# A change to a kernel

A Trainium2 kernel in raw Bass. Each change is traced through the code before it is run; then its result is given, and at the end why.

## The inputs

From the reference program:

~~~python
kernel_name = 'mk_vit_tower_cls_d1_tok_img256_r4_f965d7'
~~~

The reference program's inputs, by name, type and shape:

~~~text
x: float32 [32, 64, 64, 3]
cls_tok: float32 [1, 1, 64]
L0_tok_fc0_w: float32 [3, 32]
L0_tok_fc0_b: float32 [32]
L0_tok_sw0: float32 [32, 32, 20, 20]
L0_tok_cw0: float32 [32, 32]
L0_tok_cb0: float32 [32]
L0_tok_sw1: float32 [32, 32, 20, 20]
L0_tok_cw1: float32 [32, 32]
L0_tok_cb1: float32 [32]
L0_tok_sw2: float32 [32, 32, 20, 20]
L0_tok_cw2: float32 [32, 32]
L0_tok_cb2: float32 [32]
L0_tok_sw3: float32 [32, 32, 20, 20]
L0_tok_cw3: float32 [32, 32]
L0_tok_cb3: float32 [32]
L0_tok_fc1_w: float32 [32, 64]
L0_tok_fc1_b: float32 [64]
L0_tok_fc2_w: float32 [64, 1]
L0_tok_fc2_b: float32 [1]
L0_attn_w_qkv: float32 [64, 192]
L0_attn_b_qkv: float32 [192]
L0_attn_w_proj: float32 [64, 64]
L0_attn_b_proj: float32 [64]
L0_ffn_gate_w: float32 [64, 64]
L0_ffn_lattice_weights: float32 [64, 64, 64]
L0_ffn_out_w: float32 [64, 64]
L0_ffn_out_b: float32 [64]
L0_ffn_ln_g: float32 [64]
L0_ffn_ln_b: float32 [64]
~~~

## The kernel

This version passes the check below. Parts that the changes do not touch are left out, as marked.

~~~python
from contextlib import ExitStack
import concourse.bass as bass
from concourse import mybir
NIMG, GRID, CH, MODES, LAYERS = 32, 64, 32, 20, 4
FC = 64
RI = 2
B4 = 4
NG = 4
GIMG = B4 * NG
PASSES = NIMG // GIMG
PIX = GRID * GRID
BANK = 512
KYG = MODES // B4
KXD = MODES // B4
MIXB = KYG * KXD
# ... lines 16 to 32 left out
TOK = GRID + 1
HEADS, HD = 8, 8
EXPERTS, TOPK = 64, 6
RADIUS = 32
EH = EXPERTS // 2
EPS = 1e-5
NT = NIMG * TOK
BC = 4
NC = NIMG // BC
CT = BC * TOK
NZ = 5
ZT = NT // NZ
VH = HD + 1
LW = EXPERTS + 2
SENTINEL = -3.0e38
LB = 8
LK = NIMG // LB
PAIRS = EXPERTS // 2
PROJECT_AT = [(k + 2) * PAIRS + 8 + 2 * i for k in range(LK - 1) for i in range(LB // BC)]
ADD_AT = [n + 2 for n in PROJECT_AT]
CENTRE_AT = [(k + 2) * PAIRS + 14 for k in range(LK - 1)]
# ... lines 54 to 59 stand in the diff
CONST_LOADS = 8
F32, BF16 = mybir.dt.float32, mybir.dt.bfloat16
ALU = mybir.AluOpType
ACT = mybir.ActivationFunctionType
AX = mybir.AxisListType
class Count:
    def __init__(self, sem, per_turn, unit=1, credit=0):
        self.sem, self.stride, self.unit, self.credit = sem, per_turn * unit, unit, credit
class Steps:
    def __init__(self, eng):
        self.eng, self.turn = eng, 0
    def wait(self, count, done):
        value = self.turn * count.stride + done * count.unit + count.credit
# ... lines 73 to 76 left out
def vit_kernel(nc, coords_w, coords_c, expand0, fc0_t, tables, spec_w, fc1_w, fc1_b, fc2_w, fc2_b,
# ... lines 78 to 81 left out
    with ctx:
        def sb(name, shape, dt=F32):
            return ctx.enter_context(nc.sbuf_tensor(name, shape, dt))
        def sem(name):
            return ctx.enter_context(nc.semaphore(name))
        X = sb("X", [128, NG, B4, 4, 4, GRID])
        XC = sb("XC", [128, GIMG, 2, GRID])
        WORK = sb("WORK", [128, 2 * 5120])
        SPEC = sb("SPEC", [128, KYG, MODES, RI * GIMG])
        SW = sb("SW", [128, RING, B4, MODES * CH])
        MIXED = sb("MIXED", [128, MIXB * 128])
        S0 = sb("S0", [128, NOCT * SPW])
        work, spec_mem = WORK[:], SPEC[:].rearrange("p a b c -> p (a b c)")
        pieces = [SW[:, i] for i in range(RING)]
        XP = work[:, 0:4096].rearrange("p (s h u c v) -> p s h u c v", s=4, h=2, c=CH, v=2)
        Z = [work[:, at:at + 1024].rearrange("p (y c v) -> p y c v", c=CH, v=2) for at in (8192, 9216, 6144, 7168)]
        COORDS = work[:, 8192:10240].rearrange("p (s h u c v) -> p s h u c v", s=NOCT, h=2, c=CH, v=2)
        ZC = work[:, 0:2048].rearrange("p (s y c v) -> p s y c v", s=NOCT, c=CH, v=2)
        G = work[:, 0:8192].rearrange("p (s b h o v) -> p s b h o v", s=2, b=B4, o=CH, v=2)
        MODE = [m.rearrange("p (y k o) -> p y k o", y=2, o=2 * CH)
                for m in (work[:, 8192:8192 + 2 * MODES * CH], spec_mem[:, 0:2 * MODES * CH])]
        FH = work[:, 4096:8192].rearrange("p (r n) -> p r n", n=BANK)
        HO = work[:, 8192:10240].rearrange("p (a b) -> p a b", a=4)
        DW = sb("DW", [128, 2, 2 * Q])
        EW = sb("EW", [128, 3 * GRID])
        ident = sb("ident", [128, 128])
# ... lines 108 to 118 left out
        GATE, WO, OB = sb("GATE", [GRID, EXPERTS]), sb("WO", [128, GRID]), sb("OB", [TOK, GRID])
# ... lines 120 to 123 left out
        T1 = work[:, 0:5120].rearrange("p (s a b) -> p s a b", s=2, a=KOUT)
        TR = work[:, 5120:10240].rearrange("p (r a b c) -> p r a b c", r=2, a=B4, b=MODES)
        PSALL = ctx.enter_context(nc.psum_tensor("PSALL", [128, 8, BANK], F32))
        PS = [PSALL[:, i, :] for i in range(8)]
# ... lines 128 to 148 left out
        ho_out = Count(sem("hidden_stored"), NG, unit=128)
        arena = X[:].rearrange("p g b q c w -> p (g b q c w)")
        H = arena[0:TOK, 0:2048].rearrange("p (b d) -> p b d", b=NIMG)
        Y = arena[0:TOK, 2048:6144].rearrange("p (b t d) -> p b t d", b=NIMG, t=2)
        TMP = arena[0:TOK, 6144:8192].rearrange("p (b d) -> p b d", b=NIMG)
        YT = arena[:, 8192:8192 + NT]
        QTW = arena[:, 10272:10272 + NT + 128]
        QT = QTW[0:GRID, 0:NT]
        KT = arena[0:GRID, 12352:12352 + NT]
# ... lines 158 to 160 left out
        modes_mem = TR.rearrange("p r a b c -> p (r a b c)")
        sw_mem = SW[:].rearrange("p a b c -> p (a b c)")
        KMZ = sw_mem[:, 8320:8320 + 2 * HEADS * CT].rearrange("p (r h t) -> p r h t", r=2, h=HEADS)
        KM = KMZ[0:GRID]
        HT = HEADS * TOK
        PR = sw_mem[0:TOK, 0:4 * HT].rearrange("p (r h t) -> p r h t", r=4, h=HEADS)
        PTZ = sw_mem[:, 4 * HT:6 * HT].rearrange("p (r h t) -> p r h t", r=2, h=HEADS)
# ... lines 168 to 177 stand in the diff
        REST = [sw_mem[:, at:at + NT] for at in (6 * HT + 1024, 6 * HT + 1024 + NT)]
        WE = spec_mem[:, 0:EXPERTS // 2 * GRID].rearrange("p (e d) -> p e d", d=GRID)
        SEL = sw_mem[:, 6 * HT:6 * HT + 1024].bitcast(BF16).rearrange("p (e n) -> p e n", n=128)
        SQ = T1[0:TOK].rearrange("p s a b -> p (s a b)")[:, 0:NIMG * GRID].rearrange("p (b d) -> p b d", b=NIMG)
        M8 = spec_mem[0:TOK, 2560:2560 + NIMG * 8].rearrange("p (b e) -> p b e", b=NIMG)
# ... lines 183 to 185 left out
        st = sb("st", [TOK, 4, NIMG])
# ... lines 187 to 190 left out
        we_in, sel_ready, zeros_set = sem("expert_weights_loaded"), sem("selector_ready"), sem("part_zeros_set")
        nv_full, nv_ready, em_ready, nw_ready = sem("outside_full"), sem("outside_ready"), sem("exp_max_ready"), sem("outside_weighed")
        ones_set = sem("ones_set")
        high_ready, rest_ready, mid_ready, lo_ready = sem("high_ready"), sem("rest_ready"), sem("middle_ready"), sem("low_ready")
        dve_step = sem("dve_step")
        var_ready, dev_ready = sem("variance_ready"), sem("deviation_ready")
        centred, squared, y_ready = sem("centred"), sem("squared"), sem("layernorm_ready")
        hb_ready, hl_ready, ob_ready = sem("residual_and_bias_ready"), sem("residual_and_shift_ready"), sem("output_bias_ready")
        sum_ready, mean_ready, square_sum_ready = sem("sums_ready"), sem("means_ready"), sem("square_sums_ready")
        inverse_ready, half_ready = sem("inverse_deviations_ready"), sem("first_half_normalized")
        chosen, weighed, ln_ready, scaled = sem("chosen"), sem("chosen_weighed"), sem("last_layernorm_ready"), sem("last_scaled")
        yt_full, yt_ready = sem("yt_full"), sem("yt_ready")
# ... lines 203 to 205 left out
        km_ready, s_full, s_ready = sem("masked_keys_ready"), sem("scores_full"), sem("scores_ready")
        max_ready, sub_ready, exp_ready = sem("max_ready"), sem("shifted_ready"), sem("exp_ready")
        pt_full, pt_ready = sem("pt_full"), sem("pt_ready")
        o_full, o_ready = sem("o_full"), sem("o_ready")
        ot_full, ot_ready = sem("ot_full"), sem("ot_ready")
        pj_full, pj_ready = sem("projected_full"), sem("projected_ready")
# ... lines 212 to 217 stand in the diff
        out_ready, last_ready, out_stored = sem("out_ready"), sem("last_chunk_ready"), sem("out_stored")
        SPR = [PSALL[:, 2 * i:2 * i + 2, 0:4 * TOK] for i in range(2)]
        PTP = PSALL[:, 4:6, 0:4 * TOK]
        def straight(eng, d, x):
            at = 64 * x + RI * B4 * d
            eng.dma_start(MODE[0][at:at + RI * B4].rearrange("p y k o -> p y (k o)"),
                          MIXED[NG * x:128:2 * NG, d * MODES * CH:(d + 1) * MODES * CH]
                          ).then_inc(straight_in.sem, 16)
        def tail_sync(sp):
            sp.dma_start(H[1:TOK, NIMG - B4:], hidden_tokens[:, NIMG - B4:]).then_inc(last_h_in, 16)
            sp.dma_start(WE, w_expert).then_inc(we_in, 16)
            for k in range(LK):
                a = slice(k * LB, (k + 1) * LB)
# ... lines 231 to 234 left out
                sp.dma_start(out.rearrange("b t d -> t b d")[:, a], TMP[:, a]).then_inc(out_stored, 16)
            sp.wait_ge(out_stored, 16 * LK)
        def tail_tensor(pe):
            pe.wait_ge(tail_w, 16 * TAIL_LOADS)
            pe.wait_ge(wide_zeroed, 1)
            def transposes(c, src, width, dst, full):
                for i in range(BC):
                    m = pe.transpose(dst[0:width, i * TOK:(i + 1) * TOK], src(c * BC + i), ident[0:TOK, 0:TOK])
                m.then_inc(full, 1)
            def qkv(c):
                pe.wait_ge(yt_ready, c + 1)
                x = YT[:, c * CT:(c + 1) * CT]
                if c:
                    pe.wait_ge(q_ready, c)
                pe.matmul(PS[2][:, 0:CT], WQKVZ[:, 0:2 * GRID], x, start=True, stop=True).then_inc(q_full, 1)
                if c:
                    pe.wait_ge(k_ready, c)
                pe.matmul(PS[3][:, 0:CT], WQKVZ[:, GRID:3 * GRID], x, start=True, stop=True).then_inc(k_full, 1)
                if c:
                    pe.wait_ge(v_ready, c)
                for i in range(BC):
                    b = c * BC + i
                    m = pe.matmul(PS[4][0:TOK, i * GRID:(i + 1) * GRID], YT[0:GRID, b * TOK:(b + 1) * TOK],
# ... lines 258 to 265 left out
            for i in range(6):
                pe.matmul(PS[7], ident[:], TABLES[:, :, 0:128], start=True, stop=True)
            for c in range(NC + 2):
                if c < NC:
                    pe.wait_ge(y_ready, c * BC // LB + 1)
                    if c >= 2:
                        pe.wait_ge(yt_ready, c - 1)
                    transposes(c, lambda b: Y[:, b, 0, :], GRID, PS[c % 2], yt_full)
                if 1 <= c <= NC:
# ... lines 275 to 277 left out
            def scores(b):
                if b == 0:
                    pe.wait_ge(q_ready, NC)
                    pe.wait_ge(k_ready, NC)
                    pe.wait_ge(v_ready, NC)
                    pe.wait_ge(yt_ready, NC)
                    pe.wait_ge(nv_ready, NC)
# ... lines 285 to 290 left out
                if b >= 2:
                    pe.wait_ge(s_ready, b - 1)
# ... lines 293 to 297 left out
            def turn_probs(b):
# ... lines 299 to 301 left out
                for h in range(HEADS):
                    m = pe.transpose(PTP[0:TOK, h // 4, h % 4 * TOK:(h % 4 + 1) * TOK], PR[:, b % 4, h, :],
                                     ident[0:TOK, 0:TOK])
                m.then_inc(pt_full, 1)
            def values(b):
                pe.wait_ge(pt_ready, b + 1)
                if b % BC == 0 and b:
                    pe.wait_ge(o_ready, b // BC)
# ... lines 310 to 314 left out
            def turn_attended(c):
                pe.wait_ge(o_ready, c + 1)
                if c:
                    pe.wait_ge(pj_ready, c)
                transposes(c, lambda b: O[:, b, :], GRID, PS[7], ot_full)
            def project(c):
                pe.wait_ge(ot_ready, c + 1)
                for i in range(BC):
# ... lines 323 to 361 stand in the diff
            pe.wait_ge(zeros_set, 2)
            def broadcast(n):
                z, ep = n // PAIRS, n % PAIRS
                if ep == 0:
                    pe.wait_ge(lo_ready, 2 * -(-(z + 1) * ZT // CT))
                if n >= 4 and n % 2 == 0:
                    pe.wait_ge(zx_ready, n // 2 - 1)
                m = pe.matmul(PS[n % 4][:, 0:ZT], SEL[:, ep % (EH // 2), :], PARTS3[2 * ep // EH][:, z * ZT:(z + 1) * ZT],
# ... lines 370 to 381 left out
            def output_projection(c):
                pe.wait_ge(lt_ready, -(-(c + 1) * CT // ZT))
                if c == 0:
                    pe.wait_ge(rest_ready, 2 * NC)
# ... lines 386 to 400 left out
            for c in range(len(PROJECT_AT), NC):
                output_projection(c)
        def tail_scalar(act):
            act.wait_ge(tail_w, 16 * TAIL_LOADS)
            def feature_rows(c, rows, done):
                act.wait_ge(yt_full, done + c + 1)
                nc.scalar.copy(YT[0:rows, c * CT:(c + 1) * CT], PS[c % 2][0:rows, 0:CT]).then_inc(yt_ready, 1)
            def deviation(n, k):
                a = slice(k * LB, (k + 1) * LB)
                act.wait_ge(var_ready, n * LK + k + 1)
                nc.scalar.activation(st[:, 2, a], st[:, 1, a], ACT.Sqrt).then_inc(dev_ready, 1)
            def mask_keys(c, heads):
                for h in heads:
                    nc.scalar.activation(KM[:, c % 2, h, :], KT[:, c * CT:(c + 1) * CT], ACT.Copy,
# ... lines 415 to 417 left out
            feature_rows(0, GRID, 0)
            for c in range(NC):
# ... lines 420 to 424 left out
                if c + 1 < NC:
                    feature_rows(c + 1, GRID, 0)
                act.wait_ge(q_full, c + 1)
                nc.scalar.activation(QT[:, c * CT:(c + 1) * CT], PS[2][0:GRID, 0:CT], ACT.Identity, bias=BQK[:, 0:1]
                                     ).then_inc(q_ready, 1)
                act.wait_ge(k_full, c + 1)
                nc.scalar.activation(KT[:, c * CT:(c + 1) * CT], PS[3][0:GRID, 0:CT], ACT.Identity, bias=BQK[:, 1:2]
                                     ).then_inc(k_ready, 1)
                if c:
# ... lines 434 to 440 stand in the diff
                        act.wait_ge(s_full, c * BC)
                    mask_keys(c + 1, range(2 * r, 2 * r + 2))
                if 1 <= i <= NIMG:
                    b = i - 1
                    act.wait_ge(sub_ready, b + 1)
                    nc.scalar.activation(PR[:, b % 4], PR[:, b % 4], ACT.Exp).then_inc(exp_ready, 1)
                    if b % BC == BC - 1:
                        a = slice(b - BC + 1, b + 1)
                        nc.scalar.activation(emx[:, a], smx[:, a], ACT.Exp, scale=-1.0).then_inc(em_ready, 1)
                if i >= LAG and i - LAG < NIMG:
                    b = i - LAG
                    act.wait_ge(pt_full, b + 1)
                    if b >= 2:
                        act.wait_ge(o_full, b - 1)
# ... lines 455 to 494 stand in the diff
                act.wait_ge(zx_used, (z + 1) * PAIRS // 2)
                nc.scalar.copy(LT[:, z * ZT:(z + 1) * ZT], PS[4 + z % 2][:, 0:ZT]).then_inc(lt_ready, 1)
            deviation(2, LK - 1)
        def outside_sums_out(act, c):
            act.wait_ge(nv_full, c + 1)
            nc.scalar.copy(NV[:, c * BC:(c + 1) * BC, :], PS[5 + c % 2][0:TOK, 0:BC * GRID].rearrange("p (b d) -> p b d", b=BC)
                           ).then_inc(nv_ready, 1)
        def turn_out(act, c):
            act.wait_ge(ot_full, c + 1)
            nc.scalar.copy(OT[:, c % 2, :], PS[7][0:GRID, 0:CT]).then_inc(ot_ready, 1)
        def tail_pool(pool):
            pool.wait_ge(tail_w, 16 * TAIL_LOADS)
            def square(n, k):
                a = slice(k * LB, (k + 1) * LB)
                pool.wait_ge(centred, n * LK + k + 1)
                nc.gpsimd.tensor_tensor(Y[:, a, 1, :] if n < 2 else SQ[:, a], TMP[:, a], TMP[:, a], ALU.mult).then_inc(squared, 1)
            pool.wait_ge(mix_full.sem, PASSES * LAYERS * mix_full.stride)
            nc.gpsimd.memset(KMZ[GRID:128], 0.0).then_inc(keys_zeroed, 1)
# ... lines 513 to 518 stand in the diff
                a = slice(k * LB, (k + 1) * LB)
                nc.gpsimd.tensor_tensor(H[:, a], H[:, a], BP[:].unsqueeze(1).broadcast_to([TOK, LB, GRID]), ALU.add).then_inc(hb_ready, 1)
            def weigh_outside(c):
                a = slice(c * BC, (c + 1) * BC)
                pool.wait_ge(em_ready, c + 1)
                nc.gpsimd.tensor_tensor(NV[:, a].rearrange("p b (h e) -> p (b h) e", h=HEADS),
# ... lines 525 to 532 stand in the diff
                                            smx[:, i, :].unsqueeze(2).broadcast_to([TOK, HEADS, TOK]),
                                            ALU.subtract).then_inc(sub_ready, 1)
                if i < 3 * SELECTED:
                    r, e = EH * (i // SELECTED), i % SELECTED * 8
                    pool.wait_ge(sub_ready, i + 1)
                    nc.gpsimd.tensor_copy(SEL[r:r + EH].rearrange("p a n -> p (a n)").rearrange("p (e n) -> p e n", e=EH)[:, e:e + 8],
                                          ident[r:r + EH, r + e:r + e + 8].unsqueeze(2).broadcast_to([EH, 8, GRID])
                                          ).then_inc(sel_ready, 1)
                    pool.wait_ge(sel_ready, i + 1)
                if i == 3 * SELECTED:
                    pool.wait_ge(sub_ready, i + 1)
                    nc.gpsimd.memset(SEL[3 * EH:128], 0.0).then_inc(sel_ready, 1)
                    pool.wait_ge(sel_ready, i + 1)
                if i < NIMG and i % LB == 5:
# ... lines 547 to 573 stand in the diff
                if k < LK - 1:
                    a = slice(k * LB, (k + 1) * LB)
                    pool.wait_ge(ln_ready, k + 1)
                    nc.gpsimd.tensor_tensor(TMP[:, a], TMP[:, a], LNG[:].unsqueeze(1).broadcast_to([TOK, LB, GRID]), ALU.mult
                                            ).then_inc(scaled, 1)
                    pool.wait_ge(scaled, k + 1)
                    nc.gpsimd.tensor_tensor(TMP[:, a], TMP[:, a], H[:, a], ALU.add).then_inc(out_ready, 1)
        def tail_vector(dve):
            steps = [0]
            def link(ins):
                steps[0] += 1
                ins.then_inc(dve_step, 1)
                dve.wait_ge(dve_step, steps[0])
            def over(x, n=LB):
                return x.unsqueeze(2).broadcast_to([TOK, n, GRID])
            def rows(x, n):
                return x.unsqueeze(1).broadcast_to([TOK, n, GRID])
            def centre(src, k):
                a = slice(k * LB, (k + 1) * LB)
                link(nc.vector.reduce_sum(st[:, 0, a], src[:, a], AX.X))
                link(nc.vector.tensor_scalar(st[:, 0, a], st[:, 0, a], 1.0 / GRID, None, ALU.mult))
                nc.vector.tensor_tensor(TMP[:, a], src[:, a], over(st[:, 0, a]), ALU.subtract).then_inc(centred, 1)
            def variances(squares, n, k):
                a = slice(k * LB, (k + 1) * LB)
                dve.wait_ge(squared, n * LK + k + 1)
                link(nc.vector.reduce_sum(st[:, 1, a], squares[:, a], AX.X))
                nc.vector.tensor_scalar(st[:, 1, a], st[:, 1, a], 1.0 / GRID, EPS, ALU.mult, ALU.add).then_inc(var_ready, 1)
            def deviations(n, k):
                a = slice(k * LB, (k + 1) * LB)
                dve.wait_ge(dev_ready, n * LK + k + 1)
                link(nc.vector.reciprocal(st[:, 3, a], st[:, 2, a]))
                return a
            def first_norm(k):
                a = deviations(0, k)
                nc.vector.tensor_tensor(Y[:, a, 0, :], TMP[:, a], over(st[:, 3, a]), ALU.mult).then_inc(y_ready, 1)
            def in_head(m):
                if m in (9, 10):
                    if m == 9:
                        dve.wait_ge(fc1_full.sem, fc1_full.stride + GIMG)
                        dve.wait_ge(h_in, 32)
                    centre(H, m - 9)
                if m in (11, 12):
                    variances(Y[:, :, 1, :], 0, m - 11)
# ... lines 617 to 619 left out
            def tail():
                dve.wait_ge(tail_w, 16 * TAIL_LOADS)
                variances(Y[:, :, 1, :], 0, 2)
# ... lines 623 to 625 left out
                for c in range(NC):
                    heads = lambda x: x.rearrange("p b (h e) -> p b h e", h=HEADS)
                    if c == 2:
                        dve.wait_ge(last_h_in, 16)
                        centre(H, LK - 1)
                        variances(Y[:, :, 1, :], 0, LK - 1)
# ... lines 632 to 634 left out
                    nc.vector.tensor_tensor(V[:, c * BC:(c + 1) * BC, :, 0:HD],
                                            heads(PS[4][0:TOK, 0:BC * GRID].rearrange("p (b d) -> p b d", b=BC)),
                                            heads(rows(BV[:], BC)), ALU.add).then_inc(v_ready, 1)
                def attended(c):
                    a = slice(c * BC, (c + 1) * BC)
# ... lines 640 to 643 left out
                    nc.vector.reciprocal(inverse.unsqueeze(2), sums[:, :, HD:VH])
                    dve.wait_ge(nw_ready, c + 1)
                    link(nc.vector.tensor_tensor(heads(O[:, a, :]), sums[:, :, 0:HD], heads(NV[:, a, :]), ALU.subtract))
                    nc.vector.tensor_tensor(heads(O[:, a, :]), heads(O[:, a, :]),
                                            inverse.unsqueeze(2).broadcast_to([TOK, BC * HEADS, HD]), ALU.mult).then_inc(o_ready, 1)
                def residual(c):
                    a = slice(c * BC, (c + 1) * BC)
                    dve.wait_ge(pj_full, c + 1)
# ... lines 652 to 658 stand in the diff
                            dve.wait_ge(pt_full, i - 3)
                        nc.vector.tensor_tensor(
                            PR[:, i % 4].rearrange("p (a h) t -> p a (h t)", a=2), SPR[i % 2][0:TOK],
                            BAND4[:].unsqueeze(1).broadcast_to([TOK, 2, 4 * TOK]), ALU.mult).then_inc(s_ready, 1)
                        dve.wait_ge(s_ready, i + 1)
                        nc.vector.reduce_max(smx[:, i, :], PR[:, i % 4], AX.X).then_inc(max_ready, 1)
                    if LAG + 1 <= i <= NIMG + LAG and (i - LAG - 1) % BC == BC - 1:
                        attended((i - LAG - 1) // BC)
                    if LAG + 2 < i < NIMG + LAG + 3 and (i - LAG - 3) % BC == BC - 1:
                        residual((i - LAG - 3) // BC)
                    if i >= LN_STEP:
                        k, step = (i - LN_STEP) // LB, (i - LN_STEP) % LB
                        a, past = slice(k * LB, (k + 1) * LB), slice((k - 1) * LB, k * LB)
                        if k < LK and step == 0:
                            dve.wait_ge(pj_ready, (k + 1) * LB // BC)
                            nc.vector.reduce_sum(st[:, 0, a], H[:, a], AX.X).then_inc(sum_ready, 1)
                        if k < LK and step == 1:
                            dve.wait_ge(sum_ready, k + 1)
                            nc.vector.tensor_scalar(st[:, 0, a], st[:, 0, a], 1.0 / GRID, None, ALU.mult).then_inc(mean_ready, 1)
                        if k < LK and step == 2:
                            dve.wait_ge(mean_ready, k + 1)
                            nc.vector.tensor_tensor(TMP[:, a], H[:, a], over(st[:, 0, a]), ALU.subtract).then_inc(centred, 1)
                        if k < LK and step == 5:
                            dve.wait_ge(squared, LK + k + 1)
                            nc.vector.reduce_sum(st[:, 1, a], Y[:, a, 1, :], AX.X).then_inc(square_sum_ready, 1)
# ... lines 684 to 737 stand in the diff
                        dve.wait_ge(ob_ready, 1)
                    dve.wait_ge(f_full, c + 1)
                    nc.vector.tensor_tensor(F[:, a, :], PS[6 + c % 2][0:TOK, 0:BC * GRID].rearrange("p (b d) -> p b d", b=BC),
                                            F[:, a, :], ALU.add).then_inc(f_ready, 1)
                def centre_last(k):
                    dve.wait_ge(f_ready, (k + 1) * LB // BC)
                    centre(F, k)
                def finish_last(k):
                    variances(SQ, 2, k)
                    a = deviations(2, k)
                    nc.vector.tensor_tensor(TMP[:, a], TMP[:, a], over(st[:, 3, a]), ALU.mult).then_inc(ln_ready, 1)
                for n in range(0, NZ * PAIRS, 2):
# ... lines 750 to 753 left out
                    nc.vector.tensor_tensor(ZX[:, n % ZR:n % ZR + 2, :], PSALL[:, n % 4:n % 4 + 2, 0:ZT],
                                            YT[:, z * ZT:(z + 1) * ZT].unsqueeze(1).broadcast_to([128, 2, ZT]), ALU.mult
# ... lines 756 to 762 left out
                for c in range(len(ADD_AT), NC):
# ... lines 764 to 766 left out
                a = slice(NIMG - LB, NIMG)
                dve.wait_ge(ln_ready, LK)
                link(nc.vector.tensor_tensor(TMP[:, a], TMP[:, a], rows(LNG[:], LB), ALU.mult))
                nc.vector.tensor_tensor(TMP[:, a], TMP[:, a], H[:, a], ALU.add).then_inc(last_ready, 1)
# ... lines 771 to 773 left out
        def _(sp):
            def load_coords(p):
                sp.dma_start(COORDS.rearrange("p s h u c v -> p (s h u c v)"), coords_w[p]).then_inc(xw_in.sem, 16)
                sp.dma_start(XC[:].rearrange("p b c w -> p (b c w)"), coords_c[p]).then_inc(xc_in.sem, 16)
# ... lines 778 to 780 left out
            for dst, src in [(E0, expand0), (F0, fc0_t), (EW, idft_w), (ident, ident_in),
# ... lines 782 to 800 left out
            def layer(p, l):
                if l == 0 and p:
                    sp.wait_ge(ho_out.sem, p * ho_out.stride)
# ... lines 804 to 808 left out
                for n in range(1, NG):
                    sp.dma_start(spec_scr[n].rearrange("x j m -> j x m"),
                                 MIXED[n:128:NG].rearrange("j (x m) -> j x m", x=KXD)).then_inc(stored[n].sem, 16)
# ... lines 812 to 820 left out
            for p in range(PASSES):
                for l in range(LAYERS):
                    layer(p, l)
                    if l == LAYERS - 1 and p + 1 < PASSES:
# ... lines 825 to 827 left out
                    if l + 1 < LAYERS or p + 1 < PASSES:
                        load_pieces((l + 1) % LAYERS)
                for n in range(NG):
                    if p == PASSES - 1 and n == 1:
                        sp.wait_ge(ho_out.sem, ho_out.stride)
                        sp.dma_start(H[0:1], cls_rows).then_inc(h_in, 16)
                        sp.dma_start(H[1:TOK, 0:GIMG], hidden_tokens[:, 0:GIMG]).then_inc(h_in, 16)
                    if p == PASSES - 1 and n == NG - 1:
                        sp.wait_ge(ho_out.sem, ho_out.stride + 128 * n)
                        sp.dma_start(H[1:TOK, GIMG:NIMG - B4], hidden_tokens[:, GIMG:NIMG - B4]).then_inc(middle_h_in, 16)
                    passes.wait(fc2_ready, B4 * (n + 1))
                    for d in range(4):
                        for q in range(2):
                            sp.dma_start(
                                hid_scr[p, n].rearrange("b (j q d n) -> q d j b n", j=2, q=2, d=4)[q, d],
                                HO[Q * d:Q * d + 2, :, 256 * q:256 * q + 256]).then_inc(ho_out.sem, 16)
                passes.next()
            sp.wait_ge(ho_out.sem, PASSES * NG * 128)
            tail_sync(sp)
        @block.tensor
        def _(pe):
            pe.sem_inc(piece_used.sem, piece_used.credit)
            pe.sem_inc(x_full.sem, x_full.credit)
# ... lines 851 to 863 left out
            def columns(r):
# ... lines 865 to 867 left out
                elif r:
# ... lines 869 to 942 left out
            def inverse_rows(l, n, y):
# ... lines 944 to 946 left out
                elif y == 0:
# ... lines 948 to 958 left out
            def pointwise(l, n, t):
                for half in range(2):
                    if n or t:
                        turn.wait(x_ready, 2 * (2 * n + t) - 1 + half)
                    elif l == 0:
                        passes.wait(xc_in, 1)
                    for z in range(2):
                        p, bank = 2 * z + half, PS[2 * half + z]
                        row = slice(Q * p, Q * p + Q)
                        for q in range(4):
                            col = slice(Q * q, Q * q + Q)
                            if l == 0:
                                pe.matmul(bank[col, :], W0[row, SETS * q + t, :],
                                          XC[row, n * B4:(n + 1) * B4].rearrange("p b c w -> p (b c w)"),
                                          start=True, stop=True, skip_group_check=True, tile_position=(Q * p, Q * q))
                            else:
                                pe.matmul(bank[col, :], TABLES[row, l, 0:CH],
                                          X[row, n, :, q, 2 * t:2 * t + 2, :].rearrange("p b c w -> p b (c w)"),
# ... lines 977 to 1004 left out
            def keep_busy(count):
                for i in range(count):
                    pe.matmul(spec_bank[0][:, :], ident[:], work[:, 0:BANK], start=True, stop=True)
            def layer(p, l):
# ... lines 1009 to 1015 left out
                for n in range(NG):
                    for t in range(SETS):
                        if n == NG - 1 and t and l < LAYERS - 1:
                            columns(0)
                        if n == NG - 1 and t and l == LAYERS - 1 and p + 1 < PASSES:
# ... lines 1021 to 1076 left out
        def _(act):
            act.sem_inc(x_ready.sem, x_ready.credit)
# ... lines 1079 to 1085 left out
            def mixed(p, l):
# ... lines 1087 to 1092 left out
                if l == 0 and p:
                    act.wait_ge(ho_out.sem, p * ho_out.stride)
# ... lines 1095 to 1102 left out
            def first_spectrum():
                firsts.wait(s0_full, 1)
                nc.scalar.copy(S0[:], PS[2][:, 0:NOCT * SPW]).then_inc(s0_ready.sem, 1)
# ... lines 1106 to 1139 left out
        def _(dve):
# ... lines 1141 to 1143 left out
            dve.sem_inc(g_ready.sem, g_ready.credit)
            dve.wait_ge(first_consts, 32)
            turn, cols, passes, firsts = Steps(dve), Steps(dve), Steps(dve), Steps(dve)
            def pixels_onto_partitions(k):
# ... lines 1148 to 1153 left out
                nc.vector.transpose(XP[:, k % 4].rearrange("p h u c v -> p (h u) v c"),
                                    X[:, n, b].rearrange("p q c (h w) -> p h (q c) w", h=2)).then_inc(xp_ready.sem, 1)
# ... lines 1156 to 1196 left out
            for p in range(PASSES):
# ... lines 1198 to 1205 left out
                for m in range(GIMG):
                    if m % 4 == 0 and m:
                        passes.wait(ho_out, m // 4)
# ... lines 1209 to 1215 left out
                if p + 1 < PASSES:
                    passes.wait(ho_out, NG)
# ... lines 1218 to 1332 left out
~~~

## The check

Each version is built for the chip and then run in the instruction-level simulator with its race detector on. The run must end, and the outputs must be finite and agree with the reference within bounds. A version can fail by a data race, a semaphore race, a deadlock, NaN or inf, wrong values, a read of memory that it has not written, or a refusal by the build. The simulator fills memory that was never written with NaN and refuses most reads of bytes that still belong to an earlier tile.

## Change 1, to the kernel above

~~~diff
--- before.py
+++ after.py
@@ -54,6 +54,8 @@
 FINISH_AT = [(k + 2) * PAIRS + 20 for k in range(LK - 1)]
 ZR = 6
 LN_STEP = 13
+ROWS_AT, CHOICE_AT, PARTS_AT = 26, 32, 40
+TAIL_STEPS = PARTS_AT + LB * (LK - 1) + 7
 SELECTED = EXPERTS // 16
 LAG = 3
 TAIL_LOADS = 13
@@ -168,10 +170,12 @@
         PT = PTZ[0:TOK]
         NV = TMP
         OT = MIXED[0:GRID, 0:2 * CT].rearrange("p (r t) -> p r t", r=2)
-        LG = arena[0:TOK, 12352:12352 + NIMG * LW].rearrange("p (b e) -> p b e", b=NIMG)
-        LR = MIXED[0:TOK, 0:NIMG * LW].rearrange("p (b e) -> p b e", b=NIMG)
-        SC = arena[0:TOK, 10272:10272 + NIMG * EXPERTS].rearrange("p (b e) -> p b e", b=NIMG)
-        SC3 = work[0:TOK, 0:NIMG * 6 * EH].rearrange("p (b g t e) -> p g b t e", b=NIMG, g=2, t=3)
+        LG = modes_mem[0:TOK, NT:NT + NIMG * LW].rearrange("p (b e) -> p b e", b=NIMG)
+        LR = MIXED[0:TOK, 640:640 + NIMG * LW].rearrange("p (b e) -> p b e", b=NIMG)
+        SC = XC[0:TOK].rearrange("p b c w -> p (b c w)").rearrange("p (b e) -> p b e", b=NIMG)
+        SC3 = [m.rearrange("p (b g t e) -> p b g t e", b=LB, g=2, t=3)
+               for m in (modes_mem[0:TOK, 0:LB * 6 * EH], arena[0:TOK, 14432:14432 + LB * 6 * EH])]
+        F = SC
         ZX = modes_mem[:, NT:NT + ZR * ZT].rearrange("p (r t) -> p r t", r=ZR)
         LT = modes_mem[:, 0:NT]
         PARTS3 = [sw_mem[:, g * NT // 2:(g + 1) * NT // 2].bitcast(BF16) for g in range(2)]
@@ -212,6 +216,7 @@
         lg_full, lg_ready = sem("logits_full"), sem("logits_ready")
         le_ready, lx_ready, sc_ready = sem("shifted_logits_ready"), sem("exp_logits_ready"), sem("expert_scores_ready")
         st_full = sem("st_full")
+        gt_full, gt_ready = sem("gate_rows_full"), sem("gate_rows_ready")
         bc_full, zx_ready, zx_used = sem("broadcast_full"), sem("zx_ready"), sem("zx_used")
         lt_full, lt_ready = sem("lt_full"), sem("lt_ready")
         f_full, f_ready = sem("ffn_full"), sem("ffn_ready")
@@ -323,39 +328,56 @@
                     m = pe.matmul(PS[7][0:TOK, i * GRID:(i + 1) * GRID], OT[:, c % 2, i * TOK:(i + 1) * TOK], WP[:],
                                   start=True, stop=True)
                 m.then_inc(pj_full, 1)
-            for i in range(NIMG + LAG + 3):
+            def gate_rows(c):
+                if c == 0:
+                    pe.wait_ge(pj_ready, (ROWS_AT - 5) // BC)
+                elif c == 1:
+                    pe.wait_ge(pj_ready, (ROWS_AT - 5) // BC + 1)
+                elif c == 2:
+                    pe.wait_ge(s_ready, NIMG)
+                if c % 2 == 0:
+                    pe.wait_ge(y_ready, LK + c * BC // LB + 1)
+                if c:
+                    pe.wait_ge(lg_ready, c)
+                transposes(c, lambda b: Y[:, b].rearrange("p t d -> p (t d)"), 128, PS[7] if c < 2 else PS[0], gt_full)
+            def gate_logits(c):
+                pe.wait_ge(gt_ready, c + 1)
+                for i in range(BC):
+                    b = c * BC + i
+                    m = pe.matmul((PS[7] if c < 2 else PS[1])[0:TOK, i * EXPERTS:(i + 1) * EXPERTS], YT[0:GRID, b * TOK:(b + 1) * TOK],
+                                  GATE[:], start=True, stop=True)
+                m.then_inc(lg_full, 1)
+            def score_rows(c):
+                if c == 0:
+                    pe.wait_ge(o_ready, NC)
+                    pe.wait_ge(pj_ready, NC)
+                for g in range(2):
+                    pe.wait_ge(sc_ready, c * BC // LB + 1)
+                    if c:
+                        pe.wait_ge(rest_ready, 2 * c - 1 + g)
+                    transposes(c, lambda b: SC3[b // LB % 2][:, b % LB, g].rearrange("p t e -> p (t e)"), 3 * EH, PS[6 + g], st_full)
+            for i in range(TAIL_STEPS):
                 if i < NIMG:
                     scores(i)
                 if LAG <= i < NIMG + LAG:
                     turn_probs(i - LAG)
                 if i >= LAG + 1 and i - LAG - 1 < NIMG:
                     values(i - LAG - 1)
-                if i > LAG + 2 and (i - LAG - 3) % BC == BC - 1:
+                if LAG + 2 < i < NIMG + LAG + 3 and (i - LAG - 3) % BC == BC - 1:
                     project((i - LAG - 3) // BC)
-                if i > LAG + 1 and (i - LAG - 2) % BC == BC - 1:
+                if LAG + 1 < i < NIMG + LAG + 2 and (i - LAG - 2) % BC == BC - 1:
+                    if i > ROWS_AT:
+                        pe.wait_ge(lg_ready, min((i - ROWS_AT) // BC + 1, 2))
                     turn_attended((i - LAG - 2) // BC)
-            for c in range(NC + 1):
-                if c < NC:
-                    pe.wait_ge(y_ready, LK + c * BC // LB + 1)
-                    if c >= 2:
-                        pe.wait_ge(yt_ready, NC + c - 1)
-                    transposes(c, lambda b: Y[:, b].rearrange("p t d -> p (t d)"), 128, PS[c % 2], yt_full)
-                if c:
-                    pe.wait_ge(yt_ready, NC + c)
-                    if c >= 3:
-                        pe.wait_ge(lg_ready, c - 2)
-                    for i in range(BC):
-                        b = (c - 1) * BC + i
-                        m = pe.matmul(PS[2 + (c - 1) % 2][0:TOK, i * EXPERTS:(i + 1) * EXPERTS],
-                                      YT[0:GRID, b * TOK:(b + 1) * TOK], GATE[:], start=True, stop=True)
-                    m.then_inc(lg_full, 1)
-            for c in range(NC):
-                for g in range(2):
-                    pe.wait_ge(sc_ready, 2 * (c // 2) + g + 1)
-                    if c:
-                        pe.wait_ge(rest_ready, 2 * c - 1 + g)
-                    transposes(c, lambda b: SC3[:, g, b].rearrange("p t e -> p (t e)"), 3 * EH, PS[6 + g], st_full)
-            pe.wait_ge(yt_ready, 2 * NC)
+                c, step = (i - ROWS_AT) // BC, (i - ROWS_AT) % BC
+                if 0 <= c < NC and step == 0:
+                    gate_rows(c)
+                if 0 <= c < NC and step == 1:
+                    gate_logits(c)
+                k, step = (i - PARTS_AT) // LB, (i - PARTS_AT) % LB
+                if 0 <= k < LK and step in (0, 2):
+                    score_rows(k * LB // BC + step // 2)
+            pe.wait_ge(gt_ready, NC)
             pe.wait_ge(lg_ready, NC)
             pe.wait_ge(we_in, 16)
             pe.wait_ge(sel_ready, 3 * SELECTED + 1)
@@ -434,7 +456,30 @@
                     outside_sums_out(act, c - 1)
             outside_sums_out(act, NC - 1)
             act.wait_ge(k_ready, NC)
-            for i in range(LN_STEP + LK * LB):
+            def exp_logits(k):
+                a = slice(k * LB, (k + 1) * LB)
+                act.wait_ge(le_ready, k + 1)
+                nc.scalar.activation(SC[:, a], SC[:, a], ACT.Exp).then_inc(lx_ready, 1)
+            def gate_rows_out(c):
+                act.wait_ge(gt_full, c + 1)
+                nc.scalar.copy(YT[:, c * CT:(c + 1) * CT], (PS[7] if c < 2 else PS[0])[:, 0:CT]).then_inc(gt_ready, 1)
+            def gate_logits_out(c):
+                act.wait_ge(lg_full, c + 1)
+                if c == 0:
+                    act.wait_ge(ho_out.sem, PASSES * ho_out.stride)
+                nc.scalar.copy(LG[:, c * BC:(c + 1) * BC, 0:EXPERTS],
+                               (PS[7] if c < 2 else PS[1])[0:TOK, 0:BC * EXPERTS].rearrange("p (b e) -> p b e", b=BC)).then_inc(lg_ready, 1)
+            def high_part(c):
+                for g in range(2):
+                    act.wait_ge(st_full, 2 * c + g + 1)
+                    nc.scalar.copy(PARTS3[g][0:3 * EH, c * CT:(c + 1) * CT], PS[6 + g][0:3 * EH, 0:CT]).then_inc(high_ready, 1)
+            def middle_part(c):
+                for g in range(2):
+                    act.wait_ge(rest_ready, 2 * c + g + 1)
+                    for r in (EH, 2 * EH):
+                        m = nc.scalar.copy(PARTS3[g][r:r + EH, c * CT:(c + 1) * CT], REST[g][r:r + EH, c * CT:(c + 1) * CT])
+                    m.then_inc(mid_ready, 1)
+            for i in range(TAIL_STEPS):
                 if i < NIMG - BC:
                     c, r = i // BC, i % BC
                     if r == 0 and c:
@@ -455,40 +500,20 @@
                     nc.scalar.copy(PT[:, b % 2].rearrange("p (a h) t -> p a (h t)", a=2), PTP[0:TOK]).then_inc(pt_ready, 1)
                 if LAG + 1 < i < NIMG + LAG + 2 and (i - LAG - 2) % BC == BC - 1:
                     turn_out(act, (i - LAG - 2) // BC)
-                if i >= LN_STEP + 7 and (i - LN_STEP - 7) % LB == 0:
+                if LN_STEP + 7 <= i < LN_STEP + 7 + LK * LB and (i - LN_STEP - 7) % LB == 0:
                     deviation(1, (i - LN_STEP - 7) // LB)
-            def exp_logits(k):
-                a = slice(k * LB, (k + 1) * LB)
-                act.wait_ge(le_ready, k + 1)
-                nc.scalar.activation(SC[:, a], SC[:, a], ACT.Exp).then_inc(lx_ready, 1)
-            for c in range(NC + 1):
-                if c < NC:
-                    feature_rows(c, 128, NC)
-                if c:
-                    a = slice((c - 1) * BC, c * BC)
-                    act.wait_ge(lg_full, c)
-                    nc.scalar.copy(LG[:, a, 0:EXPERTS],
-                                   PS[2 + (c - 1) % 2][0:TOK, 0:BC * EXPERTS].rearrange("p (b e) -> p b e", b=BC)
-                                   ).then_inc(lg_ready, 1)
-                if c >= 4 and c % 2 == 0:
-                    exp_logits(c // 2 - 2)
-            def high_part(c):
-                for g in range(2):
-                    act.wait_ge(st_full, 2 * c + g + 1)
-                    nc.scalar.copy(PARTS3[g][0:3 * EH, c * CT:(c + 1) * CT], PS[6 + g][0:3 * EH, 0:CT]).then_inc(high_ready, 1)
-            def middle_part(c):
-                for g in range(2):
-                    act.wait_ge(rest_ready, 2 * c + g + 1)
-                    for r in (EH, 2 * EH):
-                        m = nc.scalar.copy(PARTS3[g][r:r + EH, c * CT:(c + 1) * CT], REST[g][r:r + EH, c * CT:(c + 1) * CT])
-                    m.then_inc(mid_ready, 1)
-            for c in range(NC):
-                high_part(c)
-                if c == 2:
-                    exp_logits(LK - 1)
-                if c:
-                    middle_part(c - 1)
-            middle_part(NC - 1)
+                c, step = (i - ROWS_AT) // BC, (i - ROWS_AT) % BC
+                if 0 <= c < NC and step == 0:
+                    gate_rows_out(c)
+                if 0 <= c < NC and step == 1:
+                    gate_logits_out(c)
+                if i >= CHOICE_AT + 2 and (i - CHOICE_AT - 2) % LB == 0 and (i - CHOICE_AT - 2) // LB < LK:
+                    exp_logits((i - CHOICE_AT - 2) // LB)
+                k, step = (i - PARTS_AT) // LB, (i - PARTS_AT) % LB
+                if 0 <= k < LK and step in (0, 2):
+                    high_part(k * LB // BC + step // 2)
+                if 0 <= k < LK and step in (3, 5):
+                    middle_part(k * LB // BC + step // 4)
             for z in range(NZ):
                 if z >= 2:
                     deviation(2, z - 2)
@@ -513,6 +538,9 @@
             pool.wait_ge(keys_zeroed, 1)
             nc.gpsimd.memset(PTZ[GRID:128], 0.0).then_inc(probs_zeroed, 1)
             pool.wait_ge(probs_zeroed, 1)
+            for g in range(2):
+                nc.gpsimd.memset(PARTS3[g][3 * EH:128], 0.0).then_inc(zeros_set, 1)
+                pool.wait_ge(zeros_set, g + 1)
             for k in range(LK):
                 square(0, k)
             def residual_and_bias(k):
@@ -525,8 +553,22 @@
                                         NV[:, a].rearrange("p b (h e) -> p (b h) e", h=HEADS),
                                         emx[:, a].rearrange("p b h -> p (b h)").unsqueeze(2).broadcast_to([TOK, BC * HEADS, HD]),
                                         ALU.mult).then_inc(nw_ready, 1)
+            def chosen_scores(k):
+                a = slice(k * LB, (k + 1) * LB)
+                pool.wait_ge(chosen, k + 1)
+                pool.wait_ge(lx_ready, k + 1)
+                if k:
+                    pool.wait_ge(lo_ready, 4 * k - 2)
+                nc.gpsimd.tensor_tensor(SC[:, a], SC[:, a], TMP[:, a], ALU.mult
+                                        ).then_inc(weighed, 1)
+            def low_part(c):
+                pool.wait_ge(weighed, min((c + 1) // 2 + 1, LK))
+                for g in range(2):
+                    pool.wait_ge(mid_ready, 2 * c + g + 1)
+                    low = PARTS3[g][2 * EH:3 * EH, c * CT:(c + 1) * CT]
+                    nc.gpsimd.tensor_tensor(low, REST[g][2 * EH:3 * EH, c * CT:(c + 1) * CT], low, ALU.subtract).then_inc(lo_ready, 1)
             pool.wait_ge(nv_ready, NC)
-            for i in range(LN_STEP + LK * LB):
+            for i in range(TAIL_STEPS):
                 if i < NIMG:
                     pool.wait_ge(max_ready, i + 1)
                     nc.gpsimd.tensor_tensor(PR[:, i % 4], PR[:, i % 4],
@@ -547,27 +589,17 @@
                     residual_and_bias(i // LB)
                 if BC <= i <= NIMG and i % BC == min(1, NIMG - i):
                     weigh_outside(i // BC - 1)
-                if i > LN_STEP and (i - LN_STEP - 3) % LB == 0:
+                if LN_STEP < i < LN_STEP + LK * LB and (i - LN_STEP - 3) % LB == 0:
                     square(1, (i - LN_STEP - 3) // LB)
-            for k in range(LK):
-                a = slice(k * LB, (k + 1) * LB)
-                pool.wait_ge(chosen, k + 1)
-                pool.wait_ge(lx_ready, k + 1)
-                nc.gpsimd.tensor_tensor(SC[:, a], SC[:, a], TMP[:, a], ALU.mult).then_inc(weighed, 1)
-            pool.wait_ge(weighed, LK)
-            for g in range(2):
-                nc.gpsimd.memset(PARTS3[g][3 * EH:128], 0.0).then_inc(zeros_set, 1)
-                pool.wait_ge(zeros_set, g + 1)
-            for c in range(NC):
-                t = slice(c * CT, (c + 1) * CT)
-                for g in range(2):
-                    pool.wait_ge(mid_ready, 2 * c + g + 1)
-                    low = PARTS3[g][2 * EH:3 * EH, t]
-                    nc.gpsimd.tensor_tensor(low, REST[g][2 * EH:3 * EH, t], low, ALU.subtract).then_inc(lo_ready, 1)
+                if i >= CHOICE_AT + 5 and (i - CHOICE_AT - 5) % LB == 0 and (i - CHOICE_AT - 5) // LB < LK:
+                    chosen_scores((i - CHOICE_AT - 5) // LB)
+                k, step = (i - PARTS_AT) // LB, (i - PARTS_AT) % LB
+                if 0 <= k < LK and step in (4, 6):
+                    low_part(k * LB // BC + step // 6)
             pool.wait_ge(lo_ready, 2 * NC)
             whole = [TOK, NIMG, GRID]
             nc.gpsimd.tensor_tensor(H, H, LNB[:].unsqueeze(1).broadcast_to(whole), ALU.add).then_inc(hl_ready, 1)
-            nc.gpsimd.tensor_tensor(SC, Y[:, :, 0, :], OB[:].unsqueeze(1).broadcast_to(whole), ALU.add).then_inc(ob_ready, 1)
+            nc.gpsimd.tensor_tensor(F, Y[:, :, 0, :], OB[:].unsqueeze(1).broadcast_to(whole), ALU.add).then_inc(ob_ready, 1)
             pool.wait_ge(hl_ready, 1)
             for k in range(LK):
                 square(2, k)
@@ -652,7 +684,46 @@
                     dve.wait_ge(hb_ready, c * BC // LB + 1)
                     nc.vector.tensor_tensor(H[:, a, :], PS[7][0:TOK, 0:BC * GRID].rearrange("p (b d) -> p b d", b=BC),
                                             H[:, a, :], ALU.add).then_inc(pj_ready, 1)
-                for i in range(LN_STEP + LK * LB + 3):
+                def choice(k, step):
+                    a = slice(k * LB, (k + 1) * LB)
+                    if step == 0:
+                        dve.wait_ge(lg_ready, (k + 1) * LB // BC)
+                        for b in range(k * LB, (k + 1) * LB):
+                            m = nc.vector.max(M8[:, b, :], LG[:, b, 0:EXPERTS])
+                        link(m)
+                    if step == 1:
+                        link(nc.vector.tensor_tensor(SC[:, a], LG[:, a, 0:EXPERTS],
+                                                     M8[:, a, 0:1].broadcast_to([TOK, LB, EXPERTS]), ALU.subtract))
+                        dve.sem_inc(le_ready, 1)
+                        link(nc.vector.memset(M8[:, a, TOPK:8], SENTINEL))
+                    if step in (2, 3):
+                        for b in range(k * LB + (step - 2) * BC, k * LB + (step - 1) * BC):
+                            m = nc.vector.match_replace(LR[:, b, :], M8[:, b, :], LG[:, b, :], -SENTINEL)
+                        link(m)
+                    if step == 4:
+                        nc.vector.tensor_tensor(TMP[:, a], LR[:, a, 0:EXPERTS], LG[:, a, 0:EXPERTS], ALU.not_equal).then_inc(chosen, 1)
+                    if step == 6:
+                        dve.wait_ge(weighed, k + 1)
+                        link(nc.vector.reduce_sum(st[:, 0, a], SC[:, a], AX.X))
+                        link(nc.vector.reciprocal(st[:, 3, a], st[:, 0, a]))
+                    if step == 7:
+                        if k >= 2:
+                            dve.wait_ge(st_full, 2 * LB // BC * (k - 1))
+                        for g in range(2):
+                            thrice = [TOK, LB, 3, EH]
+                            m = nc.vector.tensor_tensor(SC3[k % 2][:, :, g], SC[:, a, g * EH:(g + 1) * EH].unsqueeze(2).broadcast_to(thrice),
+                                                        st[:, 3, a].unsqueeze(2).unsqueeze(3).broadcast_to(thrice), ALU.mult)
+                        m.then_inc(sc_ready, 1)
+                def rest(c):
+                    t = slice(c * CT, (c + 1) * CT)
+                    for g in range(2):
+                        dve.wait_ge(high_ready, 2 * c + g + 1)
+                        nc.vector.tensor_tensor(REST[g][0:3 * EH, t], PS[6 + g][0:3 * EH, 0:CT], PARTS3[g][0:3 * EH, t], ALU.subtract
+                                                ).then_inc(rest_ready, 1)
+                for i in range(TAIL_STEPS):
+                    if i == ROWS_AT:
+                        dve.wait_ge(ho_out.sem, PASSES * ho_out.stride)
+                        link(nc.vector.memset(LG[:, :, EXPERTS:LW], SENTINEL))
                     if i < NIMG:
                         dve.wait_ge(s_full, i + 1)
                         if i >= 4:
@@ -684,54 +755,21 @@
                         if k < LK and step == 6:
                             dve.wait_ge(square_sum_ready, k + 1)
                             nc.vector.tensor_scalar(st[:, 1, a], st[:, 1, a], 1.0 / GRID, EPS, ALU.mult, ALU.add).then_inc(var_ready, 1)
-                        if k and step == 0:
+                        if 0 < k <= LK and step == 0:
                             dve.wait_ge(dev_ready, LK + k)
                             nc.vector.reciprocal(st[:, 3, past], st[:, 2, past]).then_inc(inverse_ready, 1)
-                        if k and step in (1, 2):
+                        if 0 < k <= LK and step in (1, 2):
                             at = slice((k - 1) * LB + (step - 1) * BC, (k - 1) * LB + step * BC)
                             dve.wait_ge(inverse_ready, k)
                             nc.vector.tensor_tensor(Y[:, at], TMP[:, at].unsqueeze(2).broadcast_to([TOK, BC, 2, GRID]),
                                                     st[:, 3, at].unsqueeze(2).unsqueeze(3).broadcast_to([TOK, BC, 2, GRID]), ALU.mult
                                                     ).then_inc(half_ready if step == 1 else y_ready, 1)
-                link(nc.vector.memset(LG[:, :, EXPERTS:LW], SENTINEL))
-                def choose(k):
-                    a = slice(k * LB, (k + 1) * LB)
-                    dve.wait_ge(lg_ready, (k + 1) * LB // BC)
-                    for b in range(k * LB, (k + 1) * LB):
-                        m = nc.vector.max(M8[:, b, :], LG[:, b, 0:EXPERTS])
-                    link(m)
-                    link(nc.vector.tensor_tensor(SC[:, a], LG[:, a, 0:EXPERTS],
-                                                 M8[:, a, 0:1].broadcast_to([TOK, LB, EXPERTS]), ALU.subtract))
-                    dve.sem_inc(le_ready, 1)
-                    link(nc.vector.memset(M8[:, a, TOPK:8], SENTINEL))
-                    for b in range(k * LB, (k + 1) * LB):
-                        m = nc.vector.match_replace(LR[:, b, :], M8[:, b, :], LG[:, b, :], -SENTINEL)
-                    link(m)
-                    nc.vector.tensor_tensor(TMP[:, a], LR[:, a, 0:EXPERTS], LG[:, a, 0:EXPERTS], ALU.not_equal).then_inc(chosen, 1)
-                def expert_scores(k):
-                    a = slice(k * LB, (k + 1) * LB)
-                    dve.wait_ge(weighed, k + 1)
-                    link(nc.vector.reduce_sum(st[:, 0, a], SC[:, a], AX.X))
-                    link(nc.vector.reciprocal(st[:, 3, a], st[:, 0, a]))
-                    for g in range(2):
-                        thrice = [TOK, LB, 3, EH]
-                        nc.vector.tensor_tensor(SC3[:, g, a], SC[:, a, g * EH:(g + 1) * EH].unsqueeze(2).broadcast_to(thrice),
-                                                st[:, 3, a].unsqueeze(2).unsqueeze(3).broadcast_to(thrice), ALU.mult).then_inc(sc_ready, 1)
-                def rest(k):
-                    for c in range(k * LB // BC, (k + 1) * LB // BC):
-                        t = slice(c * CT, (c + 1) * CT)
-                        for g in range(2):
-                            dve.wait_ge(high_ready, 2 * c + g + 1)
-                            nc.vector.tensor_tensor(REST[g][0:3 * EH, t], PS[6 + g][0:3 * EH, 0:CT], PARTS3[g][0:3 * EH, t], ALU.subtract
-                                                    ).then_inc(rest_ready, 1)
-                for k in range(LK + 2):
-                    if k < LK:
-                        choose(k)
-                    if 1 <= k <= LK:
-                        expert_scores(k - 1)
-                    if k >= 2:
-                        rest(k - 2)
-                F = SC
+                    k, step = (i - CHOICE_AT) // LB, (i - CHOICE_AT) % LB
+                    if 0 <= k < LK:
+                        choice(k, step)
+                    k, step = (i - PARTS_AT) // LB, (i - PARTS_AT) % LB
+                    if 0 <= k < LK and step in (2, 4):
+                        rest(k * LB // BC + step // 4)
                 def add_projection(c):
                     a = slice(c * BC, (c + 1) * BC)
                     if c == 0:
~~~

### Trace

1. Hunks in order.
 - Constants ROWS_AT=26, CHOICE_AT=32, PARTS_AT=40, TAIL_STEPS=40+24+7=71.
 - LG moves to `modes_mem`, LR to MIXED column 640, SC (and F) to XC. SC3 becomes two slots of 8 images.
 - New semaphores `gt_full`, `gt_ready`.
 - PE: `gate_rows`, `gate_logits`, `score_rows` enter the step loop, on banks 7, 0, 1, 6.
 - ACT: the matching copies, exp and part copies enter its loop.
 - Pool: PARTS3 memset is early; `chosen_scores` and `low_part` enter the loop.
 - DVE: `choice(k, step)` and `rest(c)` enter the loop; LN branches gain bounds.

2. Extents. NT=32·65=2080. LG is `modes_mem` 2080..4192, that is WORK 7200..9312. SC3[0] is `modes_mem` 0..1536 (8·192), WORK 5120..6656. SC3[1] is arena 14432..15968; KT ends at 12352+2080=14432 and the arena has 16384. LR ends at 640+2112=2752 of 3200; OT ends at 520. XC has 16·2·64=2048=32·64. All fit. SQ is WORK 0..2048, disjoint from SC3[0] and LG.

3. Does LG hit HO (WORK 8192..10240) while the stores still read it? DVE's memset follows `dve.wait_ge(ho_out.sem, PASSES * ho_out.stride)`, and ACT's first LG copy has the same wait. The stores depend only on earlier fc2 work, so no circle forms. The pad columns 64:66 and ACT's columns 0:64 are disjoint.

4. Bank 7 is shared by attended rows, projection and the gate. `turn_attended` runs at i=8,12,...,36, `project` one step later. At i=26 `gate_rows(0)` needs `pj_ready` (26-5)//4=5: projection 4 was at i=25, and DVE adds it at i=25. At i=30 it needs 6, from i=29. In reverse, `turn_attended` at i=28 waits lg_ready min(2//4+1,2)=1, at i=32 for 2, at i=36 for 2. Logits 0 and 1 are copied at 27 and 31. Between rows and logits in one bank, `gt_ready` c+1 stands. No engine pair meets there unordered.

5. From c=2 the gate uses banks 0 and 1. `gate_rows(2)`, i=34, waits `s_ready` 32, the DVE read of the last score bank at i=31. Each later c waits `lg_ready` c, which trails `gt_ready`. Broadcast into banks 0..3 follows `gt_ready` NC and `lg_ready` NC.

6. Y reads: c=0 needs y_ready 5, given at i=23; c=2 needs 6 at i=31; c=4 (i=42) needs 7 at i=39; c=6 (i=50) needs 8 at i=47. Odd c read the second half, which that increment covers.

7. YT is overwritten from i=26. Were its attention readers finished? Printed YT reads by PE are in qkv, earlier on the same queue, and matmuls complete in program order per the Trainium skill's TensorE page; ACT waits `gt_full`. Later DVE reads YT only in the ZX multiply; its waits at 750-753 are left out. PE's broadcast begins after `gt_ready` NC.

8. TMP is also NV. `choice(0,4)` writes TMP[0:8] at i=36; attended(0), (1) read it at 7 and 11, LN2 read it at 22, 23. For k=3: written at i=60, LN2 reads at 46, 47. Pool's square reads are closed by `squared` at step 5. The last-LN centring follows `weighed`. `st` rows 0 and 3 are reused at i=38+8k, after the last LN2 read at 23+8k on the same engine.

9. Choice data flow. Step 0 needs lg_ready 2,4,6,8 at i=32,40,48,56; logits come at 31,39,47,55. M8, SC and the sentinel are each behind `link`. Match halves cover b 0..3 and 4..7, and step 4 follows the second `link(m)`. ACT's exp at 34+8k needs `le_ready` from 33+8k; Pool at 37+8k needs `chosen` and `lx_ready`; DVE step 6 at 38+8k needs `weighed`. Each arrow goes forward in step number.

10. Could `sc_ready`, now one per block rather than two, leave a wait unreachable? `score_rows` asks c·4//8+1, at most 4, and four blocks give 4. Its increment sits on the second g; the first g is an earlier DVE op on a strict-FIFO engine, whose next op starts after the pipe drains unless exempt; the two read XC and write the same quadrant-0 slot, different columns. PE consumes both through that completion, so the second finishing puts the first behind it.

11. SC3 reuse: k=2 at i=55 waits st_full 4, which c=0,1 give at i=40,42. k=3 at i=63 waits 8, given by i=50. LT overwrites SC3[0] only after PE's transposes, known to ACT by `st_full`.

12. Parts pipeline, first trip: PE 40, ACT high 40, DVE rest 42, ACT mid 43, Pool low 44. PE at 42 waits rest_ready 1 for bank 6 and 2 for bank 7; ACT's high(1) at 42 waits PE, and DVE's rest(0) waits only high at 40: no loop. Last: c=7 at PE 66, DVE 68, ACT 69, Pool 70, inside 71. Banks 6, 7 are first taken after `o_ready` and `pj_ready` NC.

13. Pool's two waits: `chosen_scores(1)`, i=45, wants lo_ready 2 (low 0 at 44); k=2 at 53 wants 6 (c=2 at 52); k=3 at 61 wants 10 (c=4 at 60). `low_part` c=1 (46) wants weighed 2, c=3 (54) wants 3, c=5 (62) wants 4; all given one step earlier. No self-deadlock.

14. PARTS3 lies over PR (sw_mem 0..2080). The early memset takes partitions 96:128, PR only 0:65. `high_part` writes rows 0:96 from i=40 after `st_full`; PE's last PR transpose was at i=34, and ACT, Pool and DVE had finished with PR before it. GpSimd touches SBUF only.

15. F=SC: Pool's whole write follows `lo_ready` 16, which descends from every SC read. Removed `yt_ready` waits at 2·NC have printed replacements in `gt_ready`.

16. V, O, smx and emx are placed in lines left out (158-160, 183-185), so overlap of SC, LG, LR or SC3[1] with them cannot be tested.

17. Weighing: no printed count fails and no buffer is met early. The riskiest access is the gate in bank 7 amid attention, closed by `pe.wait_ge(lg_ready, min((i - ROWS_AT) // BC + 1, 2))` and the `pj_ready` waits. The remaining doubt is unseen aliasing. The version should pass.

Verdict before the run: it passes the check (chance of passing: 77 in 100).

### Result

The version passed the check. It also gave the right result on a Trainium2 chip.

## Why change 1 passed

A near version failed with a data race:

~~~text
PsumBankConflict: PSUM bank conflict (core 0): PE WRITE(PSALL) and the earlier DVE READ(PSALL) both use PSUM bank 7, partitions 0-31, and nothing orders them: the earlier instruction is DVE instruction #486 and engine PE is only synchronized with DVE instructions through #483.
Prior Instruction I-12312 : DVE TensorTensor wait:S[residual_and_bias_ready]>=3 out=[dt.float32@X_set+1024:[[16384, 65], [1, 256]]] in=[dt.float32@PSALL_set+3584:[[4096, 65], [1, 256]], dt.float32@X_set+1024:[[16384, 65], [1, 256]]] op=AluOpType.add  update:S[projected_ready]++1
[cut]
~~~

From that version to this one (the hunks that bear on the fault; 5 others are left out):

~~~diff
--- before.py
+++ after.py
@@ -330,23 +329,27 @@
                                   start=True, stop=True)
                 m.then_inc(pj_full, 1)
-            def gate_rows(u):
-                if u % (LB // 2) == 0:
-                    pe.wait_ge(y_ready, LK + u // (LB // 2) + 1)
-                if u:
-                    pe.wait_ge(gt_ready, u)
-                for i in range(2):
-                    m = pe.transpose(PS[7][:, CT + i * TOK:CT + (i + 1) * TOK], Y[:, 2 * u + i].rearrange("p t d -> p (t d)"),
-                                     ident[0:TOK, 0:TOK])
-                m.then_inc(gt_full, 1)
-            def gate_logits(u):
-                pe.wait_ge(gt_ready, u + 1)
-                if u:
-                    pe.wait_ge(lg_ready, u)
-                for i in range(2):
-                    b = 2 * u + i
-                    m = pe.matmul(PS[6][0:TOK, 384 + i * EXPERTS:384 + (i + 1) * EXPERTS], YT[0:GRID, b * TOK:(b + 1) * TOK], GATE[:],
-                                  start=True, stop=True)
+            def gate_rows(c):
+                if c == 0:
+                    pe.wait_ge(pj_ready, (ROWS_AT - 5) // BC)
+                elif c == 1:
+                    pe.wait_ge(pj_ready, (ROWS_AT - 5) // BC + 1)
+                elif c == 2:
+                    pe.wait_ge(s_ready, NIMG)
+                if c % 2 == 0:
+                    pe.wait_ge(y_ready, LK + c * BC // LB + 1)
+                if c:
+                    pe.wait_ge(lg_ready, c)
+                transposes(c, lambda b: Y[:, b].rearrange("p t d -> p (t d)"), 128, PS[7] if c < 2 else PS[0], gt_full)
+            def gate_logits(c):
+                pe.wait_ge(gt_ready, c + 1)
+                for i in range(BC):
+                    b = c * BC + i
+                    m = pe.matmul((PS[7] if c < 2 else PS[1])[0:TOK, i * EXPERTS:(i + 1) * EXPERTS], YT[0:GRID, b * TOK:(b + 1) * TOK],
+                                  GATE[:], start=True, stop=True)
                 m.then_inc(lg_full, 1)
             def score_rows(c):
+                if c == 0:
+                    pe.wait_ge(o_ready, NC)
+                    pe.wait_ge(pj_ready, NC)
                 for g in range(2):
                     pe.wait_ge(sc_ready, c * BC // LB + 1)
@@ -364,15 +367,17 @@
                     project((i - LAG - 3) // BC)
                 if LAG + 1 < i < NIMG + LAG + 2 and (i - LAG - 2) % BC == BC - 1:
+                    if i > ROWS_AT:
+                        pe.wait_ge(lg_ready, min((i - ROWS_AT) // BC + 1, 2))
                     turn_attended((i - LAG - 2) // BC)
-                k, step = (i - ROWS_AT) // LB, (i - ROWS_AT) % LB
-                if 0 <= k < LK and 1 <= step <= LB // 2:
-                    gate_logits(k * LB // 2 + step - 1)
-                if 0 <= k < LK and step < LB // 2:
-                    gate_rows(k * LB // 2 + step)
+                c, step = (i - ROWS_AT) // BC, (i - ROWS_AT) % BC
+                if 0 <= c < NC and step == 0:
+                    gate_rows(c)
+                if 0 <= c < NC and step == 1:
+                    gate_logits(c)
                 k, step = (i - PARTS_AT) // LB, (i - PARTS_AT) % LB
                 if 0 <= k < LK and step in (0, 2):
                     score_rows(k * LB // BC + step // 2)
-            pe.wait_ge(gt_ready, UNITS)
-            pe.wait_ge(lg_ready, UNITS)
+            pe.wait_ge(gt_ready, NC)
+            pe.wait_ge(lg_ready, NC)
             pe.wait_ge(we_in, 16)
             pe.wait_ge(sel_ready, 3 * SELECTED + 1)
~~~

The weakest point is PSUM bank 7. It carries `turn_attended`, `project` and, for c=0 and 1, the gate's rows and logits, while DVE's `residual` reads projections from it. At i=26 `gate_rows(0)` follows `project(4)`, issued at i=25. `pe.wait_ge(pj_ready, (ROWS_AT - 5) // BC)` gives 5, so `residual(4)` has finished reading. The c=1 wait gives 6. `pe.wait_ge(lg_ready, min((i - ROWS_AT) // BC + 1, 2))` guards the other direction.

The near version had neither wait. Its `gate_rows` wrote `PS[7][:, CT + i * TOK:...]`, waiting only on `y_ready` and `gt_ready`. The DVE read the message names is `residual(4)`: PSALL+3584 is 7·512, X+1024 is 4·256, and `residual_and_bias_ready`>=3 is 4·4//8+1. The PE write is not named; likely it is the first gate transposes at i=26. Columns 0:256 and 260 onward are disjoint, which does not help: the message and the Trainium skill's PSUM page both decide by bank and 32-partition quadrant, not by address.

From c=2 the passing version moves the gate to banks 0 and 1, behind `pe.wait_ge(s_ready, NIMG)`.

The trace in hindsight. The forecast was right. Step 4 decided it: `pj_ready` values 5 and 6 and the `lg_ready` waits 1, 2, 2 recount correctly, and step 17 named that same access as the riskiest. Steps 5, 9, 12 and 13 also recount. Step 7 left the later ZX waits unseen, and step 16 left the placement of V, O, smx and emx untested; the pass settles both for the simulated program, and the chip run gave the right result. Step 10 leaned on DVE drain order with `unless exempt`; its stronger ground is that both score writes precede the one increment on the same in-order engine.

To carry over. When new TensorE work is interleaved into a PSUM bank that another engine still evacuates, count the evacuation semaphore at the exact loop step, in both directions; disjoint columns of the bank do not replace that wait.
